# A change to a kernel

A Trainium2 kernel in Tile. Each change is traced through the code before it is run; then its result is given, and at the end why.

## The kernel

This version passes the check below. Parts that the changes do not touch are left out, as marked.

~~~python
from contextlib import ExitStack
import numpy as np
import concourse.bass as bass
import concourse.tile as tile
from concourse import mybir
from concourse.masks import make_identity
from concourse._compat import with_exitstack
F32 = mybir.dt.float32
I32 = mybir.dt.int32
AF = mybir.ActivationFunctionType
ALU = mybir.AluOpType
AX = mybir.AxisListType
P = 128
N = 256
D = 256
DC = 192
CW = 96
# ... lines 18 to 20 left out
KC = D // P
SUM_HIGH = 1e15
# ... lines 23 to 26 left out
    ("L0_xcond_ln2_w", D, P), ("L0_xcond_ln2_b", D, P), ("L0_xcond_g2_b", D, P), ("L0_xcond_b2_b", D, P),
    ("L0_xcond_ff_b1", 4 * D, P), ("L0_xcond_ca_lnc_w", D, P), ("L0_xcond_ca_lnc_b", D, P),
    ("L1_xcond_ln1_w", D, P), ("L1_xcond_ln1_b", D, P), ("L1_xcond_ln2_w", D, P), ("L1_xcond_ln2_b", D, P),
    ("L1_xcond_ln3_w", D, P), ("L1_xcond_ln3_b", D, P), ("L1_xcond_bmod", 6 * D, P), ("L1_xcond_b1", 4 * D, P),
    ("L1_xcond_bqkv", 2 * D, P), ("L1_xcond_bq", D, P), ("L1_xcond_bk", D, P),
]
@with_exitstack
# ... lines 34 to 40 stand in the diff
    work = ctx.enter_context(tc.tile_pool(name="work", bufs=2))
    stat = ctx.enter_context(tc.tile_pool(name="stat", bufs=4))
    psum = ctx.enter_context(tc.tile_pool(name="psum", bufs=1, space=bass.MemoryType.PSUM))
    banks = psum.tile([P, 8, 512], F32, name="banks")
    def bank(i, *inner):
        flat = banks[:, i, :]
# ... lines 47 to 60 stand in the diff
    }))
    ident = work.tile([P, P], F32, tag="ctx", name="ident")
    make_identity(nc, ident)
    neg_half = const.tile([P, NT], F32, name="neg_half")
    nc.gpsimd.memset(neg_half, -0.5)
    ones = const.tile([P, 1], F32, name="ones")
    nc.gpsimd.memset(ones, 1.0)
    fold = const.tile([P, 32], F32, name="fold")
    mask = const.tile([P, 6], F32, name="mask")
    rope = const.tile([P, 2, N], F32, name="rope")
    dram = ctx.enter_context(tc.tile_pool(name="dram", bufs=1, space=bass.MemoryType.DRAM))
    sums_seen = dram.tile([4 * NB, 4, 4, N], F32, name="sums_seen")
# ... lines 73 to 76 left out
    rows = work.tile([n_rows, P], F32, tag="m0", name="rows")
    cols = const.tile([P, n_rows], F32, name="cols")
    def column(name, c):
        r, _, w = row_of[name]
        return cols[0:w, r + c : r + c + 1]
# ... lines 82 to 86 left out
    cond = work.tile([NB, D], F32, tag="m1", name="cond")
# ... lines 88 to 95 left out
        for _ in range(n):
# ... lines 97 to 99 left out
    def condition():
# ... lines 101 to 111 left out
        pr = bank(4, n_rows)
# ... lines 113 to 115 left out
        w = wpool.tile([P, KC, 2, D], F32, tag="mod", name=f"mod_{name}", bufs=1)
# ... lines 117 to 123 left out
        addend = stat.tile([P, KC, NB], F32, tag="add", name=f"add_{name}", bufs=4)
# ... lines 125 to 143 left out
    def modulation_turned(name, at, w, *vectors):
# ... lines 145 to 150 left out
        flat = work.tile([32, 2 * D], F32, tag="m0", name=f"flat_{name}")
        nc.gpsimd.memset(flat, 0.0)
        nc.scalar.copy(flat[0:NB], pm)
        blocks = work.tile([32, 2 * KC, 4, 32], F32, tag="m1", name=f"blocks_{name}")
# ... lines 155 to 168 left out
        at = 2 * (i - 1) * D
# ... lines 170 to 176 left out
    def chunked(src, p=P):
# ... lines 178 to 182 left out
    def wtile(shape, tag, name, bufs=1):
        return wpool.tile(shape, F32, tag=tag, name=name, bufs=bufs)
    def load_layer0_attention(kind, part, between=None):
        halves = [slice(i * 512, (i + 1) * 512) for i in range(4)]
        wkv_src = chunked(a[f"{kind}_wkv"])
        w = {}
        if part in ("first", "last"):
            i = ("first", "last").index(part)
            wk, wq = (wtile([P, 2, 512], f"w{n}{i}", f"w{n}{i}_{kind}") for n in "kq")
# ... lines 192 to 197 left out
            w["wv"] = wtile([P, 2, H * 64], "wv", f"wv_{kind}")
# ... lines 199 to 208 left out
        w = wtile([P, KC, 3 * D], "wv", "wqkv_b")
# ... lines 210 to 216 left out
    def load_layer1_cross(part):
        if part != "early":
            return {}
        wqk = wtile([P, 2, 2, D], "wk0", "wqk_c")
        nc.sync.dma_start(out=wqk[:, 0], in_=chunked(a["L1_xcond_Wq"]))
        nc.sync.dma_start(out=wqk[:, 1], in_=chunked(a["Wk_filled"]))
        wv = wtile([P, 2, D], "wk1", "wv_c")
# ... lines 224 to 230 left out
    def load_ffn(w1n, w2n, b1n, b2n, key, part):
        if part in ("first", "last"):
            i = ("first", "last").index(part)
            w1 = wtile([P, KC, 2 * D], f"wq{i}", f"w1{i}_{key}")
# ... lines 235 to 242 left out
    def zero_values():
        for i in range(2):
            wide_v.append(work.tile([P, NT, 8, 64], F32, tag="v", name=f"wide_v{i}"))
# ... lines 246 to 298 left out
    def fetched_context(turned, name):
        raw = work.tile([P, 2, N], F32, tag="fetched", name=f"fetched_{name}")
        for g in range(4):
            tail = 4 + g % 2
            nc.sync.dma_start(
                out=raw[32 * g : 32 * g + 32],
# ... lines 305 to 312 stand in the diff
    ctx_tiles = {}
    def load_ctx(job):
        b, key = job["b"], job["key"]
        if job["layer"] == 0:
            t = work.tile([P, NT, DC], F32, tag="ctx", name=f"ctx_{key}")
            nc.sync.dma_start(out=t, in_=a["ctx_768"][b].rearrange("(t p) d -> p t d", p=P))
# ... lines 319 to 322 left out
    def prepare_moments(job):
        job["moments"] = moments(xs[job["b"]], job["key"])
    def prepare_norm(job):
        job["turned"] = turn(normalized(xs[job["b"]], job.pop("moments"), D, job["key"]), 4, job["key"])
        add_bias(job)
    def add_bias(job):
        x = xs[job["b"]]
        for t in range(NT):
            nc.gpsimd.tensor_tensor(x[:, t, :], x[:, t, :], job["phase"]["w"]["bo"], ALU.add)
    def context_moments(job):
        if job["cross"] and job["layer"] == 0:
            job["cmoments"] = moments(ctx_tiles[job["key"]], f"c{job['key']}")
    def prepare_context(job):
        if job["cross"] and job["layer"] == 0:
            key = job["key"]
            found = job.pop("cmoments")
            job["cturned"] = turn_context(normalized(ctx_tiles.pop(key), found, DC, f"c{key}"), f"c{key}")
    def prepare_fetch(job):
        job["hraw"] = fetched(job.pop("turned"), 4, job["key"])
        if "cturned" in job:
            job["craw"] = fetched_context(job.pop("cturned"), f"c{job['key']}")
# ... lines 344 to 353 stand in the diff
        elif job["layer"] == 0:
            job["kT"] = affine(
                job.pop("craw"), P,
                lambda c: column("L0_xcond_ca_lnc_w", c), lambda c: column("L0_xcond_ca_lnc_b", c),
                "cT", f"cT_{key}",
            )
    def layer0_values(job):
        w, key, kT = job["phase"]["w"], job["key"], job["kT"]
        job["v"] = work.tile([P, NT, H * 64], F32, tag="v", name=f"v_{key}")
        halves = [slice(half * 512, (half + 1) * 512) for half in range(2)]
        places = [[bank(6 - 2 * t + half, 512) for half in range(2)] for t in range(NT)]
        for t in range(NT):
            for pv, cut in zip(places[t], halves):
                for k in range(1 if job["cross"] else 2):
                    product(pv, kT[:, k, t * P : (t + 1) * P], w["wv"][:, k, cut], k == 0, k == 1)
        for t in range(NT if job["cross"] else 0):
            for g in range(2):
                for half, (pv, cut) in enumerate(zip(places[t], halves)):
                    r, m = slice(64 * half, 64 * half + 64), slice(64 * g, 64 * g + 64)
                    nc.tensor.matmul(
                        pv[m], kT[r, 1, t * P + 64 * g : t * P + 64 * g + 64], w["wv"][r, 1, cut],
                        start=False, stop=True,
                    )
        for t in range(NT):
            for pv, cut in zip(places[t], halves):
                nc.scalar.copy(job["v"][:, t, cut], pv)
    def layer1_values(job, at, t):
        w, kT = job["phase"]["w"], job["kT"]
        if t == 0:
            if not wide_v:
                zero_values()
            job["v"] = wide_v[job["index"] % 2]
        pv = bank(at, NT, D)[:, t, :]
        for k in range(2):
            product(pv, kT[:, k, t * P : (t + 1) * P], w["wv"][:, k, :], k == 0, k == 1)
        nc.vector.tensor_tensor(
            job["v"][:, t].rearrange("p q (r e) -> p q r e", e=16)[:, :, 0:4:3, :],
            pv.rearrange("p (q r e) -> p q r e", r=2, e=16),
            w["bv"].rearrange("p (q r e) -> p q r e", r=2, e=16), ALU.add,
        )
# ... lines 394 to 402 left out
    def stage_rotary(job, u, half, first_bank):
        w, key, cross = job["phase"]["w"], job["key"], job["cross"]
        at = (2 * (u % 2) + half) * P
# ... lines 406 to 426 left out
    def stage_a(job, c, at):
        w, key = job["phase"]["w"], job["key"]
        cut = slice(c * P, (c + 1) * P)
        pq = bank(at, 2, N)
        for s, (wt, src) in enumerate(((w["wq"], job["hT"]), (w["wk"], job["kT"]))):
            for k in range(2):
                product(pq[:, s, :], wt[:, k, cut], src[:, k, :], k == 0, k == 1)
        q = work.tile([P, N], F32, tag="ctx", name=f"q_{key}_{c}")
        nc.vector.tensor_scalar(q, pq[:, 0, :], w["bq"](c), None, ALU.add)
        k1 = work.tile([P, 2, N], F32, tag=("both", "squares")[c], name=f"k_{key}_{c}", bufs=1)
        nc.vector.scalar_tensor_tensor(
            k1, pq[:, 1:2, :].to_broadcast([P, 2, N]), w["bk"](c),
            mask[:, 0:2].rearrange("p (e o) -> p e o", o=1).to_broadcast([P, 2, N]), ALU.add, ALU.mult,
        )
        for e in range(2):
            job["qk"][2 * c + e] = (q, k1[:, e, :])
    def stage_s(job, u, at):
        key = job["key"]
        pair = job["qk"].pop(u)
# ... lines 446 to 459 left out
        for p in range(2):
            pr = work.tile([P, 2, NT, N], F32, tag="pr", name=f"pr_{key}_{u}_{p}", bufs=4)
            sc = banks[:, at + 2 * p : at + 2 * p + 2, :].rearrange("p h (t n) -> p h t n", n=N)
            parts = 2 if job["layer"] == 1 and u % 2 == 0 and p == 0 else 1
            for i in range(parts):
                one = slice(i, i + 1) if parts == 2 else slice(0, 2)
# ... lines 466 to 468 left out
    def stage_t(job, u, p):
        pr = job["pr"][u][p]
        if p == 0:
            job["both"] = work.tile([P, 4, N], F32, tag="both", name=f"both_{job['key']}_{u}", bufs=1)
        nc.vector.tensor_tensor(job["both"][:, 2 * p : 2 * p + 2, :], pr[:, :, 0, :], pr[:, :, 1, :], ALU.add)
    def stage_turn(job, u):
        job["squares"] = work.tile([P, 32, 32], F32, tag="squares", name=f"squares_{job['key']}_{u}", bufs=1)
# ... lines 476 to 482 left out
    def sum_up(job, at):
        key = job["key"]
        total = bank(at, 32)
        product(total, job.pop("rows").rearrange("p u b -> p (u b)"), fold, True, True)
        r = stat.tile([P, 32], F32, tag="inv32", name=f"inv_{key}", bufs=2)
        nc.vector.reciprocal(r, total)
        n = seen[0]
        seen[0] += 1
        nc.sync.dma_start(out=sums_seen[n].rearrange("u h (b i) -> (u h b) i", i=32), in_=r)
        spread = job["spread"] = work.tile([P, 4, N], F32, tag="spread", name=f"spread_{key}", bufs=1)
        for h in range(4):
            nc.sync.dma_start(
                out=spread[32 * h : 32 * h + 32], in_=sums_seen[n][:, h, :].partition_broadcast(32)
            )
    def scale(job):
        spread = job.pop("spread")
        for u in range(4):
            part = job["raw"][u]
            nc.gpsimd.tensor_tensor(part, part, spread[:, u : u + 1, :].to_broadcast([P, 2, N]), ALU.mult)
            job["parts"].append(part)
    def layer0_sums(job, u, at):
        key, v, prs = job["key"], job["v"], job["pr"].pop(u)
        o = bank(at, 2, N)
        for half in range(2):
            for t in range(NT):
                for h in range(4):
                    col = (4 * u + h) * 64 + 32 * half
                    nc.tensor.matmul(
                        o[32 * h : 32 * h + 32, half, :], v[:, t, col : col + 32], prs[h // 2][:, h % 2, t, :],
                        start=(t == 0), stop=(t == NT - 1),
                    )
        if u % 2 == 0:
            job["halves"].append(work.tile([P, 4, N], F32, tag="part", name=f"raw_{key}_{u}", bufs=4))
        raw = job["halves"][-1][:, 2 * (u % 2) : 2 * (u % 2) + 2, :]
        nc.scalar.copy(raw, o)
        job["raw"].append(raw)
    def layer1_sums(job, c, e, at):
        key, v, prs = job["key"], job["v"], job["pr"].pop(2 * c + e)
        o = bank(at, N)
        for t in range(NT):
            for h in range(4):
                nc.tensor.matmul(
                    o[32 * h : 32 * h + 32], v[:, t, 4 * c + h, 32 * e : 32 * e + 32],
# ... lines 526 to 532 stand in the diff
            nc.scalar.activation(raw, o, AF.Copy, scale=mask[:, 0:1])
        else:
            nc.vector.scalar_tensor_tensor(raw, o, mask[:, 1:2], raw, ALU.mult, ALU.add)
        eighth = mask[:, 4 - 2 * e + c : 5 - 2 * e + c]
        if c == 0 and e == 0:
            nc.scalar.activation(sums, o, AF.Copy, scale=eighth)
        else:
            nc.vector.scalar_tensor_tensor(sums, o, eighth, sums, ALU.mult, ALU.add)
    seen = [0]
    def normalize(job):
        key, r = job["key"], job.pop("sums")
        nc.vector.reciprocal(r, r)
        n = seen[0]
        seen[0] += 1
        for h in range(4):
            nc.sync.dma_start(out=sums_seen[n, h], in_=r[32 * h : 32 * h + 32 : 8, :])
        part = job["parts"][0]
        spread = work.tile([P, 4, N], F32, tag="spread", name=f"spread_{key}", bufs=1)
# ... lines 551 to 571 stand in the diff
        folded = ph["folded"] = {2: b[0][0], 5: b[1][1]}
        for m, x, y, op in ((1, b[0][0], b[1][1], ALU.add), (3, b[0][1], b[1][1], ALU.subtract),
                            (4, b[1][0], b[0][0], ALU.subtract), (6, b[0][0], b[0][1], ALU.add),
                            (7, b[1][0], b[1][1], ALU.add)):
            if ph["kind"] == "attn":
                folded[m] = wtile([P, 4, P], "folded", f"folded_w_{m}", 5)
            elif m == 7:
                folded[m] = work.tile([P, 4, P], F32, tag="cT", name=f"folded_w_{m}")
            else:
                folded[m] = work.tile([P, 4, P], F32, tag="qk", name=f"folded_w_{m}", bufs=4)
            (nc.gpsimd if ph["kind"] == "attn" else nc.vector).tensor_tensor(folded[m], x, y, op)
    def fold_inner(job, eng, *which):
        a = [[job["halves"][k][:, :, t * P : (t + 1) * P] for k in range(2)] for t in range(2)]
        folded = job.setdefault("folded", {3: a[0][0], 4: a[1][1]})
        sums = {5: (a[0][0], a[0][1], ALU.add), 2: (a[1][0], a[1][1], ALU.add), 1: (a[0][0], a[1][1], ALU.add),
                7: (a[0][1], a[1][1], ALU.subtract), 6: (a[1][0], a[0][0], ALU.subtract)}
# ... lines 588 to 600 stand in the diff
        outer = blocks[:, 0:4:3, :]
        nc.vector.tensor_tensor(outer, outer, first[:, 0:2, :], ALU.subtract)
        nc.vector.tensor_tensor(blocks[:, 1:3, :], first[:, 0:2, :], blocks[:, 1:3, :], ALU.add)
        square = x.rearrange("p t (n i) -> p t n i", i=P)
# ... lines 605 to 611 stand in the diff
    def finish(job, at, tiles=(0, 1)):
        b, key, w = job["b"], job["key"], job["phase"]["w"]
        wt = w["wo"]
        n = 2 * len(job["parts"])
        py = bank(at, NT, D)
        for t in tiles:
            for c in range(n):
                product(
                    py[:, t, :], job["parts"][c // 2][:, c % 2, t * P : (t + 1) * P], wt[:, c, :],
                    c == 0, c == n - 1,
                )
        if tiles[-1] == 0:
            return
# ... lines 625 to 642 stand in the diff
        total = const.tile([1, 1], F32, name="total")
        nc.vector.tensor_tensor(total, both[:, 0:1], both[:, 1:2], ALU.add)
        nc.vector.tensor_scalar(flag, total, -1.0, 2.0 * P, ALU.mult, ALU.add)
    phases = [
        {"layer": 0, "kind": "attn", "cross": False, "load": lambda part: load_layer0_attention("sa", part, load_first),
         "mod_load": lambda: layer0_modulation(1, lambda: load_x(0))},
        {"layer": 0, "kind": "attn", "cross": True, "load": lambda part: load_layer0_attention("ca", part), "mod_load": None},
        {"layer": 0, "kind": "ffn", "cross": False, "mod_load": lambda: layer0_modulation(2),
         "load": lambda part: load_ffn("L0_xcond_ff_w1", "L0_xcond_ff_w2", "L0_xcond_ff_b1", "L0_xcond_ff_b2", "a", part)},
        {"layer": 1, "kind": "attn", "cross": False, "load": load_layer1_self, "mod_load": lambda: layer1_modulation(1)},
        {"layer": 1, "kind": "attn", "cross": True, "load": load_layer1_cross, "mod_load": lambda: layer1_modulation(2)},
        {"layer": 1, "kind": "ffn", "cross": False, "mod_load": lambda: layer1_modulation(3),
         "load": lambda part: load_ffn("L1_xcond_W1", "L1_xcond_W2", "L1_xcond_b1", "L1_xcond_b2", "b", part)},
    ]
    def load_first():
# ... lines 658 to 661 left out
        for dst, name in ((fold, "fold"), (mask, "mask")):
            nc.sync.dma_start(out=dst, in_=a[name])
    def load_phase(p, part):
        ph = phases[p]
        if part == "early" and ph["layer"] == 0 and p > 0:
            ph["make_mod"] = ph["mod_load"]() if ph["mod_load"] else lambda at: phases[p - 1]["mod"]
        ph.setdefault("w", {}).update(ph["load"](part))
    jobs, steps = [], []
    for p, ph in enumerate(phases):
# ... lines 671 to 676 left out
    def attention(i, layer):
        if i < len(steps):
            j, s = steps[i]
            if jobs[j]["kind"] == "attn" and jobs[j]["layer"] == layer:
                return jobs[j], s
        return None
    def scores(i):
# ... lines 684 to 690 left out
        then = attention(i + 1, 0)
# ... lines 692 to 699 left out
    for part in ("first", "last", "early"):
# ... lines 701 to 703 left out
    pr = condition()
# ... lines 705 to 707 left out
    xh = normalized(xs[0], found, D, "first")
    phases[0]["mod"] = phases[0]["make_mod"](3)
    for c in range(KC):
        for t in range(NT):
            nc.tensor.transpose(
                jobs[0]["hraw"][:, c, t * P : (t + 1) * P], xh[:, t, c * P : (c + 1) * P], ident
            )
    idle_products(3)
    prepare_input(jobs[0])
    for e in range(2):
        for half in range(2):
            rotary((jobs[0], 0), e, half)
        if e == 0:
            prepare_moments(jobs[1])
    layer0_values(jobs[0])
    scores(0)
    prepare_norm(jobs[1])
    prepare_fetch(jobs[1])
    add_bias(jobs[0])
    prepare_moments(jobs[2])
    prepare_norm(jobs[2])
    prepare_input(jobs[1])
    for i, (j, s) in enumerate(steps):
        job = jobs[j]
# ... lines 732 to 743 stand in the diff
                    load_phase(job["p"] + 1, part)
        leaving = layer0 and not ffn and job["b"] == NB - 1
        if layer0 and not ffn and job["b"] == NB - 2 and s == 1:
            load_phase(job["p"] + 1, "values")
        if leaving and s == 0:
# ... lines 749 to 802 stand in the diff
            rotary(then, 0, 0)
            stage_t(job, 2 * s + 1, 0)
            rotary(then, 0, 1)
            if late is not None and s == 1 and then:
                fold_inner(late, nc.gpsimd, 7, 6)
            if late is not None and s == 0:
                sum_up(late, 6)
            if make_mod:
                make_mod["mod"] = make_mod["make_mod"](6)
            stage_t(job, 2 * s + 1, 1)
            rotary(then, 1, 0)
            rotary(then, 1, 1)
            if leaving and s == 0:
                load_phase(job["p"] + 1, "last")
            for e in range(2):
                layer0_sums(job, 2 * s + e, 4 + e if then else e)
            stage_reduce(job, 2 * s)
            stage_turn(job, 2 * s + 1)
# ... lines 821 to 827 stand in the diff
                scale(late)
                if nxt["kind"] == "attn":
                    fold_inner(late, nc.gpsimd, 5, 2, 1)
            if nxt["kind"] == "attn" and s == 0:
                layer0_values(nxt)
            if s == 0:
                prepare_moments(third)
                context_moments(third)
                prepare_fetch(after)
            else:
# ... lines 838 to 843 stand in the diff
            then = attention(i + 1, 1)
            at = 4 * s
            if s == 0:
                prepare_fetch(after)
            if then:
                stage_a(then[0], then[1], at)
            for e in range(2):
                layer1_sums(job, s, e, at + 2 + e)
                if s == 1:
                    finish(prev, at + 1, (e,))
                elif nxt["kind"] == "attn":
                    layer1_values(nxt, at + 1, e)
            if s == 0 and prev["kind"] == "attn":
                normalize(prev)
            if s == 0:
                prepare_moments(third)
# ... lines 860 to 872 stand in the diff
    NB = a["x"].shape[0]
    assert NB >= 2
    const = ctx.enter_context(tc.tile_pool(name="const", bufs=1))
    resid = ctx.enter_context(tc.tile_pool(name="resid", bufs=1))
    wpool = ctx.enter_context(tc.tile_pool(name="wpool", bufs=2))
    work = ctx.enter_context(tc.tile_pool(name="work", bufs=2))
    stat = ctx.enter_context(tc.tile_pool(name="stat", bufs=4))
    psum = ctx.enter_context(tc.tile_pool(name="psum", bufs=3, space=bass.MemoryType.PSUM))
# ... lines 881 to 883 left out
    def evacuate(dst, src):
        flip[0] ^= 1
        if flip[0]:
            nc.scalar.copy(dst, src)
        else:
            nc.vector.tensor_copy(dst, src)
    ident = const.tile([P, P], F32, name="ident")
    make_identity(nc, ident)
    swap = const.tile([P, P], F32, name="swap")
# ... lines 893 to 916 left out
        for key, src in (
            ("q1", a["L1_xcond_bqkv"][0:D]), ("k1", a["L1_xcond_bqkv"][D : 2 * D]),
            ("q2", a["L1_xcond_bq"]), ("k2", a["L1_xcond_bk"]),
        ):
# ... lines 921 to 925 left out
    def column(name, c):
        r, _, w = row_of[name]
        return cols[0:w, r + c : r + c + 1]
# ... lines 929 to 938 left out
    for s, src in enumerate((cond, silu)):
# ... lines 940 to 942 left out
    pr = ps([P, n_rows], "p_rows")
# ... lines 944 to 946 left out
        w = wpool.tile([P, KC, 2, D], F32, tag="mod", name=f"mod_{name}", bufs=1)
# ... lines 948 to 950 left out
    def modulation(name, which, w, ln_w, ln_b, shift_b, scale_b):
# ... lines 952 to 961 left out
        for m in range(KC):
            one = stat.tile([P, NB], F32, tag="one", name=f"one_{name}_{m}")
# ... lines 964 to 976 left out
        at = 2 * (i - 1) * D
# ... lines 978 to 991 left out
    def chunked(src, p=P):
# ... lines 993 to 997 left out
    def wtile(shape, tag, name):
        return wpool.tile(shape, F32, tag=tag, name=name)
    def load_layer0_attention(kind):
# ... lines 1001 to 1005 left out
        for half in range(2):
            cut = slice(half * 512, (half + 1) * 512)
            nc.sync.dma_start(out=wq[:, :, cut], in_=chunked(a[pre + "wq"])[:, :, cut])
            nc.sync.dma_start(out=wkv[:, :, cut], in_=chunked(a[pre + "wkv"], kp)[:, :, cut])
            cut = slice(1024 + half * 512, 1024 + (half + 1) * 512)
# ... lines 1011 to 1045 left out
    def load_ffn(w1n, w2n, b1n, b2n, key):
        w1 = wtile([P, KC, 4 * D], "wq", f"w1_{key}")
# ... lines 1048 to 1068 left out
    def transposed(src, cw, name):
        pt = ps([cw, 2, N], f"p_{name}")
# ... lines 1071 to 1076 left out
    def affine(pt, cw, scale, bias, tag, name):
        dst = work.tile([cw, 2, N], F32, tag=tag, name=name)
        nc.scalar.activation(dst[:, 0, :], pt[:, 0, :], AF.Identity, bias=bias(0), scale=scale(0))
        nc.vector.tensor_scalar(dst[:, 1, :], pt[:, 1, :], scale(1), bias(1), ALU.mult, ALU.add)
        return dst
# ... lines 1082 to 1085 left out
        ctx_tiles[job["key"]] = t
    def prepare(job):
        b, key, w = job["b"], job["key"], job["phase"]["w"]
# ... lines 1089 to 1099 left out
        if job["cross"]:
            kp = CW
            src = ctx_tiles.pop(key)
            if job["layer"] == 0:
                pt = transposed(normalized(src, DC, f"c{key}"), CW, f"cT_{key}")
# ... lines 1105 to 1138 left out
        w, key = job["phase"]["w"], job["key"]
        pq = ps([P, 2, N], f"p_qk_{key}_{chunk}")
        for s, (wt, src) in enumerate(((w["wq"], job["hT"]), (w["wk"], job["kT"]))):
# ... lines 1142 to 1147 left out
    def stage_a(job, u):
        key = job["key"]
        if job["layer"] == 0:
            pq = project(job, u)
            plain = work.tile([P, 2, N], F32, tag="plain", name=f"plain_{key}_{u}")
            nc.scalar.copy(plain, pq)
            pw = ps([P, 2, N], f"p_sw_{key}_{u}")
            nc.tensor.matmul(pw, swap, plain, start=True, stop=True)
            turned = work.tile([P, 2, N], F32, tag="turned", name=f"turned_{key}_{u}")
            nc.gpsimd.tensor_tensor(turned, plain, rope[:, 0], ALU.mult)
            qk = work.tile([P, 2, N], F32, tag="qk", name=f"qk_{key}_{u}", bufs=4)
            nc.vector.tensor_tensor(qk, pw, rope[:, 1], ALU.mult)
            nc.gpsimd.tensor_tensor(qk, qk, turned, ALU.add)
            job["qk"][u] = (qk, 0, 64)
        elif u % 2 == 0:
            chunk = u // 2
            qb, kb = (head_rows[n] + chunk for n in job["phase"]["w"]["bias"])
            pq = project(job, chunk)
            qk = work.tile([P, 2, N], F32, tag="qk", name=f"qk_{key}_{u}", bufs=4)
            nc.vector.tensor_scalar(qk[:, 0, :], pq[:, 0, :], cols[:, qb : qb + 1], 0.25, ALU.add, ALU.mult)
            nc.scalar.activation(qk[:, 1, :], pq[:, 1, :], AF.Identity, bias=cols[:, kb : kb + 1])
            job["qk"][u] = (qk, 0, 16)
            job["qk"][u + 1] = (qk, 64, 16)
    def stage_s(job, u):
        key = job["key"]
        qk, at, hd = job["qk"].pop(u)
        step = 64 if job["layer"] == 0 else 32
        pr = work.tile([P, 2, NT, N], F32, tag="pr", name=f"pr_{key}_{u}", bufs=3)
# ... lines 1176 to 1194 left out
    def stage_t(job, u):
        key = job["key"]
        pr, inv = job["soft"].pop(u)
        prTs = []
        for j in range(2):
            pt = psum.tile([P, 2, N], F32, tag="t", name=f"p_t_{key}_{u}_{j}", bufs=2)
# ... lines 1201 to 1209 left out
    def stage_o(job, u):
        key = job["key"]
# ... lines 1212 to 1225 left out
        if u % units == 0:
            job["o"].append(work.tile([P, NT, 2 * units * hd], F32, tag="o", name=f"o_{key}_{u}", bufs=3))
        dst = job["o"][-1][:, :, (u % units) * 2 * hd : (u % units + 1) * 2 * hd]
# ... lines 1229 to 1233 left out
        b, key = job["b"], job["key"]
        py = ps([P, NT, D], f"p_y_{key}")
# ... lines 1236 to 1242 left out
    def finish_attention(job):
        key = job["key"]
        n = 8 if job["layer"] == 0 else 2
        parts = []
        for i in range(n // 2):
            src = job["o"][i // 2][:, :, (i % 2) * 2 * P : (i % 2 + 1) * 2 * P]
            oT = work.tile([P, 2, N], F32, tag="part", name=f"oT_{key}_{i}", bufs=6)
# ... lines 1250 to 1252 left out
    def ffn_hidden(job, u):
        w, key = job["phase"]["w"], job["key"]
        ph = ps([P, 2, N], f"p_h_{key}_{u}")
        g = work.tile([P, 2, N], F32, tag="part", name=f"g_{key}_{u}", bufs=6)
        for c in range(2):
            for k in range(KC):
                nc.tensor.matmul(
                    ph[:, c, :], w["w1"][:, k, (2 * u + c) * P : (2 * u + c + 1) * P], job["hT"][:, k, :],
                    start=(k == 0), stop=(k == KC - 1),
                )
        for c in range(2):
            nc.scalar.activation(g[:, c, :], ph[:, c, :], AF.Gelu, bias=column(w["b1"], 2 * u + c))
        job["parts"].append(g)
    def finish(job):
        if job["kind"] == "ffn":
            add_to_x(job, job["parts"], job["phase"]["w"]["w2"], 8)
        else:
            finish_attention(job)
        if job["last"]:
            nc.sync.dma_start(out=out[job["b"]].rearrange("(t p) d -> p t d", p=P), in_=xs[job["b"]])
    phases = [
# ... lines 1274 to 1283 left out
    def load_phase(p):
        ph = phases[p]
        make_mod = ph["mod_load"]() if ph["mod_load"] else None
        ph["w"] = ph["load"]()
        ph["mod"] = make_mod() if make_mod else phases[p - 1]["mod"]
    jobs, units = [], []
    for p, ph in enumerate(phases):
# ... lines 1291 to 1296 left out
    def ahead(i, stage):
# ... lines 1298 to 1316 left out
        job = jobs[j]
# ... lines 1318 to 1364 left out
def kernel(**inputs):
# ... lines 1366 to 1369 left out
    for kind in ("sa", "ca"):
# ... lines 1371 to 1384 left out
    with tile.TileContext(nc) as tc:
        with tc.tile_pool(name="verdict", bufs=1) as verdict:
# ... lines 1387 to 1392 left out
~~~

## The check

Each version is built for the chip and then run in the instruction-level simulator with its race detector on. The run must end, and the outputs must be finite and agree with the reference within bounds. A version can fail by a data race, a semaphore race, a deadlock, NaN or inf, wrong values, a read of memory that it has not written, or a refusal by the build. The simulator fills memory that was never written with NaN and refuses most reads of bytes that still belong to an earlier tile. Tile gives a tile its slot at its first write; tiles of one tag take their slots in the order in which the code first writes them, while other ready work may be reordered; a deadlock over slots is found when the kernel is built.

## Change 1, to the kernel above

~~~diff
--- before.py
+++ after.py
@@ -34,7 +34,7 @@
 def fast(ctx: ExitStack, tc: tile.TileContext, a: dict, out: bass.AP, flag):
     nc = tc.nc
     NB = a["x"].shape[0]
-    assert NB >= 11
+    assert NB >= 8 and NB % 2 == 0
     const = ctx.enter_context(tc.tile_pool(name="const", bufs=1))
     resid = ctx.enter_context(tc.tile_pool(name="resid", bufs=1))
     wpool = ctx.enter_context(tc.tile_pool(name="wpool", bufs=2))
@@ -47,14 +47,10 @@
         if len(inner) == 1:
             return flat[:, 0 : inner[0]]
         return flat[:, 0 : inner[0] * inner[1]].rearrange("p (a n) -> p a n", n=inner[1])
-    turn_of_ffn = [1]
-    def next_bank():
-        turn_of_ffn[0] = (turn_of_ffn[0] + 1) % 8
-        return turn_of_ffn[0]
-    def product(out, lhsT, rhs, start, stop):
+    def product(out, lhsT, rhs, start, stop, read_between=False):
         for g in range(4):
             cut = slice(32 * g, 32 * g + 32)
-            nc.tensor.matmul(out[cut], lhsT[:, cut], rhs, start=start, stop=stop)
+            nc.tensor.matmul(out[cut], lhsT[:, cut], rhs, start=start, stop=stop, skip_group_check=read_between)
     ctx.enter_context(tc.manual_schedule(engines={
         mybir.EngineType.PE, mybir.EngineType.DVE, mybir.EngineType.Activation, mybir.EngineType.Pool,
         mybir.EngineType.SP,
@@ -305,8 +301,8 @@
                 in_=turned[:, g : tail + 1 : tail - g].rearrange("i m t a j -> i m (t a j)"),
             )
         return raw
-    def affine(pt, cw, scale, bias, tag, name, eng=nc.gpsimd):
-        dst = work.tile([cw, 2, N], F32, tag=tag, name=name)
+    def affine(pt, cw, scale, bias, tag, name, eng=nc.gpsimd, into=None):
+        dst = work.tile([cw, 2, N], F32, tag=tag, name=name) if into is None else into
         nc.scalar.activation(dst[:, 0, :], pt[:, 0, :], AF.Identity, bias=bias(0), scale=scale(0))
         eng.tensor_scalar(dst[:, 1, :], pt[:, 1, :], scale(1), bias(1), ALU.mult, ALU.add)
         return dst
@@ -344,10 +340,17 @@
     def prepare_input(job):
         b, key = job["b"], job["key"]
         factor, addend = job["phase"]["mod"]
+        into = None
+        if job["kind"] == "ffn":
+            if b % 2 == 0:
+                job["pair"] = work.tile([P, KC, 2, N], F32, tag="v", name=f"hT_{key}")
+            else:
+                job["pair"] = jobs[job["index"] - 1]["pair"]
+            into = job["pair"][:, :, b % 2, :]
         job["hT"] = hT = affine(
             job.pop("hraw"), P,
             lambda c: factor[:, c, b : b + 1], lambda c: addend[:, c, b : b + 1], "hT", f"hT_{key}",
-            nc.vector if b == 0 and job["p"] == 0 else nc.gpsimd,
+            nc.vector if b == 0 and job["p"] == 0 else nc.gpsimd, into,
         )
         if not job["cross"]:
             job["kT"] = hT
@@ -526,7 +529,7 @@
                     prs[h // 2][:, h % 2, t, :], start=(t == 0), stop=(t == NT - 1),
                 )
         if c == 0 and e == 0:
-            job["parts"].append(work.tile([P, 4, N], F32, tag="part", name=f"oT_{key}", bufs=4)[:, 0:2, :])
+            job["parts"].append(work.tile([P, 2, N], F32, tag=f"m{job['b'] % 2}", name=f"oT_{key}"))
             job["sums"] = work.tile([P, N], F32, tag="inv", name=f"sums_{key}")
         raw, sums = job["parts"][0][:, c, :], job["sums"]
         if e == 0:
@@ -551,21 +554,111 @@
         for c in range(2):
             nc.vector.stream_shuffle(spread[:, c, :], r, [16 + 8 * c] * 16 + [8 * c] * 16)
             nc.gpsimd.tensor_tensor(part[:, c, :], part[:, c, :], spread[:, c, :], ALU.mult)
-    def ffn_hidden(job, u):
-        w, key = job["phase"]["w"], job["key"]
-        ph = bank(next_bank(), 2, N)
-        if u % 2 == 0:
-            job["halves"].append(work.tile([P, 4, N], F32, tag="part", name=f"g_{key}_{u}", bufs=4))
-        g = job["halves"][-1][:, 2 * (u % 2) : 2 * (u % 2) + 2, :]
-        for c in range(2):
-            for k in range(KC):
+    def split_weights(ph):
+        w = ph["w"]
+        a = [[w[f"w1{j}"][:, k, :] for k in range(2)] for j in range(2)]
+        if ph["layer"] == 0:
+            s12, s34 = wtile([P, 2, 512], "wk0", "split_a0"), wtile([P, 2, 512], "wk1", "split_a1")
+        else:
+            both = wtile([P, 4, 512], "wv", "split_b")
+            s12, s34 = both[:, 0:2], both[:, 2:4]
+        s1, s2, s3, s4 = ph["split"] = s12[:, 0], s12[:, 1], s34[:, 0], s34[:, 1]
+        nc.gpsimd.tensor_tensor(s1, a[1][0], a[1][1], ALU.add)
+        nc.gpsimd.tensor_tensor(s2, s1, a[0][0], ALU.subtract)
+        nc.gpsimd.tensor_tensor(s3, a[0][0], a[1][0], ALU.subtract)
+        nc.gpsimd.tensor_tensor(s4, a[0][1], s2, ALU.subtract)
+    def input_blocks(job):
+        return [[job["pair"][:, k, :, t * P : (t + 1) * P] for t in range(2)] for k in range(2)]
+    def split_input(job, part):
+        b = input_blocks(job)
+        t = work.tile([P, 2, 2, P], F32, tag="hT", name=f"split_{job['key']}_{part}")
+        job.setdefault("split", []).extend((t[:, 0], t[:, 1]))
+        t1, t2, *_ = job["split"]
+        if part == 0:
+            nc.gpsimd.tensor_tensor(t1, b[0][1], b[0][0], ALU.subtract)
+            nc.gpsimd.tensor_tensor(t2, b[1][1], t1, ALU.subtract)
+        else:
+            nc.gpsimd.tensor_tensor(t[:, 0], b[1][1], b[0][1], ALU.subtract)
+            nc.gpsimd.tensor_tensor(t[:, 1], b[1][0], t2, ALU.subtract)
+    def gelu(job, j, cut, src=None):
+        dst = job["halves"][j]
+        for i in range(4):
+            nc.scalar.activation(
+                dst[:, i, cut], dst[:, i, cut] if src is None else src[:, i, :], AF.Gelu,
+                bias=column(job["phase"]["w"]["b1"], 4 * j + i),
+            )
+    every_token, first_half, second_half = slice(0, N), slice(0, P), slice(P, N)
+    def ffn_hidden(job, q):
+        key, ph, mate = job["key"], job["phase"], jobs[job["index"] + 1]
+        a = [[ph["w"][f"w1{j}"][:, k, :] for k in range(2)] for j in range(2)]
+        b = input_blocks(job)
+        s1, s2, s3, s4 = ph["split"]
+        odd = job["b"] // 2 % 2
+        before = jobs[job["index"] - 1]
+        pending = (jobs[job["index"] - 2], before) if before["kind"] == "ffn" else None
+        main, other, side = (2 + 2 * odd, 4 - 2 * odd, 6)
+        def flat(at):
+            return banks[:, at : at + 2, :].rearrange("p b (i n) -> p (b i) n", i=2)
+        def parted(at):
+            return banks[:, at : at + 2, :].rearrange("p b (i e n) -> p (b i) e n", i=2, e=2)
+        def block(at, left, right, start):
+            for i in range(4):
                 product(
-                    ph[:, c, :], w[f"w1{u // 2}"][:, k, (2 * (u % 2) + c) * P : (2 * (u % 2) + c + 1) * P], job["hT"][:, k, :],
-                    k == 0, k == KC - 1,
+                    banks[:, at + i // 2, i % 2 * N : i % 2 * N + N].rearrange("p (e n) -> p e n", e=2),
+                    left[:, i * P : (i + 1) * P], right, start and i % 2 == 0, True, True,
                 )
-        for c in range(2):
-            nc.scalar.activation(g[:, c, :], ph[:, c, :], AF.Gelu, bias=column(w["b1"], 2 * u + c))
-        job["parts"].append(g)
+        def join(j, t, at, kept):
+            for e, one in enumerate((job, mate)):
+                for half in range(len(kept)):
+                    n = 4 // len(kept)
+                    nc.vector.tensor_tensor(
+                        one["halves"][j][:, n * half : n * half + n, t * P : (t + 1) * P],
+                        parted(at)[:, n * half : n * half + n, e, :], kept[half][:, :, e, :], ALU.add,
+                    )
+        def kept(tag, n):
+            t = work.tile([P, 4, 2, P], F32, tag=tag, name=f"kept_{key}_{n}", bufs=1)
+            nc.scalar.copy(t.rearrange("p i e n -> p i (e n)"), flat(main))
+            return [t]
+        if q == 0:
+            for one in (job, mate):
+                one["halves"] = [
+                    work.tile([P, 4, N], F32, tag=("pr", "part")[odd], name=f"g_{one['key']}_{j}", bufs=4)
+                    for j in range(2)
+                ]
+            block(main, a[0][0], b[0][0], True)
+            first = kept("both", 0)
+            block(side, s1, job["split"][0], True)
+            block(other, a[0][1], b[1][0], True)
+            join(0, 0, other, first)
+            if pending:
+                gelu(pending[0], 0, every_token)
+        elif q == 1:
+            block(main, s2, job["split"][1], False)
+            job["second"] = kept("squares", 1)
+            if pending:
+                gelu(pending[1], 0, every_token)
+        elif q == 3:
+            block(main, s3, job["split"][2], False)
+            third = []
+            for half in range(2):
+                t = work.tile([P, 2, 2, P], F32, tag="m0", name=f"kept_{key}_2{half}")
+                nc.scalar.copy(
+                    t.rearrange("p i e n -> p i (e n)"), flat(main)[:, 2 * half : 2 * half + 2, :]
+                )
+                third.append(t)
+            join(1, 1, side, third)
+            for one in (job, mate):
+                gelu(one, 1, second_half)
+        elif q == 5:
+            block(side, s4, b[1][1], False)
+            join(0, 1, side, job.pop("second"))
+        elif q == 6:
+            block(main, a[1][1], job["split"][3], False)
+            for e, one in enumerate((job, mate)):
+                if mate is jobs[-1]:
+                    gelu(one, 0, every_token)
+                gelu(one, 1, first_half, parted(main)[:, :, e, :])
+                one["parts"] = [h[:, 2 * i : 2 * i + 2, :] for h in one["halves"] for i in range(2)]
     def fold_weights(ph):
         w = ph["w"]["wo"]
         b = [[w[:, 4 * k : 4 * k + 4, n * P : (n + 1) * P] for n in range(2)] for k in range(2)]
@@ -588,13 +681,12 @@
         for m in which:
             folded[m] = work.tile([P, 4, P], F32, tag="folded", name=f"folded_{job['key']}_{m}", bufs=5)
             eng.tensor_tensor(folded[m], *sums[m])
-    def finish_folded(job, at):
+    def finish_folded(job, at, order):
         x, weights, hidden = xs[job["b"]], job["phase"]["folded"], job.pop("folded")
-        hurry = len(at) == 3
-        first, second, third = (bank(i, 4, P) for i in (at if hurry else (*at, at[1])))
+        first, second = (bank(i, 4, P) for i in at)
         places = {5: first[:, 0], 2: first[:, 1], 4: first[:, 2], 3: first[:, 3],
-                  1: third[:, 0], 7: second[:, 1], 6: second[:, 2]}
-        for m in (3, 6, 4, 5, 2, 1, 7) if hurry else places:
+                  1: second[:, 0], 7: second[:, 1], 6: second[:, 2]}
+        for m in order:
             for c in range(4):
                 product(places[m], hidden[m][:, c, :], weights[m][:, c, :], c == 0, c == 3)
         blocks = x.rearrange("p t (n i) -> p (t n) i", i=P)
@@ -605,7 +697,7 @@
         nc.vector.tensor_tensor(
             square, first[:, 2:4, :].unsqueeze(1).to_broadcast([P, 2, 2, P]), square, ALU.add
         )
-        nc.vector.tensor_tensor(outer, third[:, 0:1, :].to_broadcast([P, 2, P]), outer, ALU.add)
+        nc.vector.tensor_tensor(outer, second[:, 0:1, :].to_broadcast([P, 2, P]), outer, ALU.add)
         nc.vector.tensor_tensor(outer, second[:, 1:3, :], outer, ALU.add)
         if job["last"]:
             nc.sync.dma_start(out=out[job["b"]].rearrange("(t p) d -> p t d", p=P), in_=x)
@@ -625,18 +717,25 @@
         nc.vector.tensor_tensor(xs[b], py, xs[b], ALU.add)
     within = const.tile([P, 2], F32, name="within")
     def look_outside():
-        worst = const.tile([P, 2], F32, name="worst")
-        every = wtile([P, 4 * NB * 16 * N // P], "wv", "every")
-        nc.sync.dma_start(out=every, in_=sums_seen.rearrange("(p n) h r q -> p (n h r q)", p=4 * NB)
-                          .rearrange("p (s m) -> (p s) m", s=P // (4 * NB)))
+        worst = const.tile([P, 4], F32, name="worst")
+        m = 4 * NB * 16 * N // P // 2
+        seen_rows = sums_seen.rearrange("(p n) h r q -> p (n h r q)", p=4 * NB).rearrange(
+            "p (s m) -> (p s) m", s=P // (4 * NB)
+        )
+        every = [wtile([P, m], f"wk{i}", f"every{i}") for i in range(2)]
+        for i in range(2):
+            nc.sync.dma_start(out=every[i], in_=seen_rows[:, i * m : (i + 1) * m])
         return worst, every
     def judge(worst, every):
-        nc.vector.tensor_reduce(worst[:, 0:1], every, AX.X, ALU.add)
-        nc.vector.tensor_reduce(worst[:, 1:2], every, AX.X, ALU.min)
+        for i in range(2):
+            nc.vector.tensor_reduce(worst[:, i : i + 1], every[i], AX.X, ALU.add)
+            nc.vector.tensor_reduce(worst[:, 2 + i : 3 + i], every[i], AX.X, ALU.min)
+        nc.vector.tensor_tensor(worst[:, 0:1], worst[:, 0:1], worst[:, 1:2], ALU.add)
+        nc.vector.tensor_tensor(worst[:, 2:3], worst[:, 2:3], worst[:, 3:4], ALU.min)
         nc.vector.tensor_scalar(within[:, 0:1], worst[:, 0:1], SUM_HIGH, None, ALU.is_le)
-        nc.vector.tensor_scalar(within[:, 1:2], worst[:, 1:2], 1.0 / SUM_HIGH, None, ALU.is_ge)
+        nc.vector.tensor_scalar(within[:, 1:2], worst[:, 2:3], 1.0 / SUM_HIGH, None, ALU.is_ge)
     def count_outside():
-        pw = bank(next_bank(), 2)[0:1]
+        pw = bank(7, 2)[0:1]
         nc.tensor.matmul(pw, ones, within, start=True, stop=True)
         both = const.tile([1, 2], F32, name="both")
         nc.vector.tensor_copy(both, pw)
@@ -732,12 +831,12 @@
         ffn, layer0 = job["kind"] == "ffn", job["layer"] == 0
         prev = jobs[j - 1] if j else None
         nxt, after, third = (jobs[j + n] if j + n < len(jobs) else None for n in (1, 2, 3))
-        late = prev if not ffn else jobs[j - 2] if prev["kind"] == "ffn" else None
+        late = prev if not ffn else jobs[j - 3] if job["b"] == 2 else None
         if late is not None and (late["kind"] == "ffn" or late["layer"] == 1):
             late = None
         make_mod = None
         more = job["p"] + 1 < len(phases)
-        if s == 1 and job["b"] == (3 if ffn else 1) and more:
+        if s == 1 and job["b"] == (5 if ffn else 1) and more:
             load_phase(job["p"] + 1, "early")
             if job["layer"] == 1:
                 for part in ("first", "last"):
@@ -749,54 +848,67 @@
             load_phase(job["p"] + 1, "first")
         if layer0 and not ffn and s == 1 and job["b"] == 2:
             make_mod = phases[job["p"] + 1]
-        if ffn and layer0 and job["b"] in (2, 5, 8):
-            at = phases[3 + job["b"] // 3]
+        if ffn and layer0 and job["b"] in (2, 4, 6):
+            at = phases[2 + job["b"] // 2]
             if s == 0:
                 at["make_mod"] = at["mod_load"]()
-            if s == 3:
+            if s == 2:
                 make_mod = at
-        if ffn and layer0 and job["b"] in (3, 6, 9) and s == 3:
-            at = phases[2 + job["b"] // 3]
+        if ffn and layer0 and job["b"] in (3, 5, 7) and s == 3:
+            at = phases[2 + job["b"] // 2]
             at["mod"] = at["mod"]()
         for job_ahead, layer in ((third, 0), (after, 1)):
             if s == 0 and job_ahead is not None and job_ahead["cross"] and job_ahead["layer"] == layer:
                 load_ctx(job_ahead)
         if ffn:
-            ffn_hidden(job, s)
-            if s == 1 and prev["kind"] == "attn" and layer0:
-                sum_up(prev, next_bank())
-            if s == 2 and prev["kind"] == "attn" and not layer0:
-                finish(prev, next_bank())
-            if prev["kind"] == "ffn":
-                if s == 0:
-                    fold_inner(prev, nc.vector, 5, 2, 1, 7, 6)
-                if s == 2:
-                    finish_folded(prev, (next_bank(), next_bank()))
-            then = attention(i + 2, 1)
-            if s == 2 and then:
-                stage_a(then[0], 0, next_bank())
-            if s == 0 and prev["kind"] == "attn" and prev["layer"] == 1:
-                normalize(prev)
-            if late is not None and s == 3:
-                finish(late, next_bank())
-            if s == 2 and then:
+            q = s + 4 * (job["b"] % 2)
+            one = job if q < 4 else prev
+            before = jobs[one["index"] - 1]
+            previous = before["kind"] == "ffn"
+            if q in (0, 4) and third is not None:
+                prepare_moments(third)
+            if q == 0 and after is not None or q == 3:
+                ahead = after if q == 0 else jobs[j + 3] if j + 3 < len(jobs) else None
+                if ahead is not None:
+                    prepare_fetch(ahead)
+            then = attention(i + 3, 1)
+            if q == 5 and then:
+                stage_a(then[0], 0, 3)
                 for t in range(NT):
-                    layer1_values(then[0], next_bank(), t)
+                    layer1_values(then[0], 2 - t, t)
+            ffn_hidden(one, q)
+            if previous:
+                if q in (0, 3):
+                    folding = jobs[one["index"] - (2 if q == 0 else 1)]
+                    fold_inner(folding, nc.vector, 2, 1, 6)
+                    fold_inner(folding, nc.gpsimd, 7, 5)
+                if q in (2, 4):
+                    finish_folded(jobs[one["index"] - (2 if q == 2 else 1)], (0, 1), (4, 3, 2, 5, 1, 6, 7))
+            else:
+                if q == 0 and before["layer"] == 1:
+                    normalize(before)
+                if q == 1 and layer0:
+                    sum_up(before, 0)
+                if q == 2 and not layer0:
+                    finish(before, 0)
+                if q == 3:
+                    fold_weights(job["phase"])
+            if late is not None and q == 1:
+                finish(late, 1)
             if make_mod:
-                make_mod["mod"] = make_mod["make_mod"](next_bank())
-            if s == 1 and after is not None:
-                prepare_fetch(after)
-            if s == 1 and third is not None:
-                prepare_moments(third)
+                make_mod["mod"] = make_mod["make_mod"](5 - 2 * (job["b"] // 2 % 2))
+            if q in (1, 5) and third is not None:
                 prepare_norm(third)
-            if s == 1 and prev["kind"] == "attn":
-                fold_weights(job["phase"])
-            if s == 3 and after is not None:
+            if q in (2, 4) and after is not None:
                 prepare_input(after)
-            if s == 3 and prev["kind"] == "attn" and layer0:
-                scale(prev)
+            if q in (5, 6) and nxt is not None and nxt["kind"] == "ffn":
+                split_input(nxt, q - 5)
+            if q == 6 and not previous and layer0:
+                scale(before)
         elif layer0:
             then = attention(i + 1, 0)
+            if leaving and s == 1 and nxt["kind"] == "ffn":
+                split_weights(nxt["phase"])
             stage_t(job, 2 * s, 0)
             stage_t(job, 2 * s, 1)
             stage_turn(job, 2 * s)
@@ -821,7 +933,7 @@
             stage_reduce(job, 2 * s + 1)
             if late is not None and s == 1:
                 if then:
-                    finish_folded(late, (4, 5))
+                    finish_folded(late, (4, 5), (5, 2, 4, 3, 1, 7, 6))
                 else:
                     finish(late, 7)
             if late is not None and s == 0:
@@ -838,6 +950,9 @@
                 prepare_norm(third)
                 prepare_context(third)
                 prepare_input(after)
+                if nxt["kind"] == "ffn":
+                    for part in range(2):
+                        split_input(nxt, part)
                 if job["b"] == 0:
                     fold_weights(job["phase"])
         else:
@@ -860,13 +975,25 @@
             else:
                 prepare_norm(third)
                 prepare_input(after)
+                if job["cross"] and job["b"] == 4:
+                    split_weights(phases[job["p"] + 1])
+                if nxt["kind"] == "ffn":
+                    for part in range(2):
+                        split_input(nxt, part)
+            if job["p"] == 3 and job["b"] == 0:
+                gelu(jobs[j - 1 - s], 0, every_token)
+            if job["p"] == 3 and job["b"] == 1 and s == 0:
+                finish(jobs[j - 3], at + 1)
         scores(i + 1)
-        if job["last"] and s == 0 and job["b"] in (2, 6):
-            seen_sums = look_outside() if job["b"] == 2 else count_outside()
-        if job["last"] and s == 3 and job["b"] == 3:
+        if job["last"] and s == 0 and job["b"] == 2:
+            seen_sums = look_outside()
+        if job["last"] and s == 2 and job["b"] == 5:
             judge(*seen_sums)
-    fold_inner(jobs[-1], nc.vector, 6, 5, 2, 1, 7)
-    finish_folded(jobs[-1], (1, 2, 3))
+        if job["last"] and s == 3 and job["b"] == 7:
+            count_outside()
+    for n in (2, 1):
+        fold_inner(jobs[-n], nc.vector, 2, 1, 6, 5, 7)
+        finish_folded(jobs[-n], (2 * n - 4 + 4 * (n == 1), 2 * n - 3 + 4 * (n == 1)), (4, 3, 2, 5, 1, 6, 7))
 @with_exitstack
 def general(ctx: ExitStack, tc: tile.TileContext, a: dict, out: bass.AP):
     nc = tc.nc
~~~

### Trace

1. Hunks in order.
- Assert: NB at least 8 and even.
- `next_bank` removed; `product` gains `skip_group_check`.
- `affine` gains `into`; FFN inputs go in pairs to a tag "v" tile [P,2,2,256].
- `oT` moves from "part" to "m0"/"m1".
- `ffn_hidden` becomes a seven-product scheme on banks 2 to 7, tags "wk0", "wk1", "wv", "hT", "both", "squares", "m0", "pr", "part".
- `finish_folded` takes two banks and an order.
- `every` splits over "wk0"/"wk1"; `count_outside` uses bank 7.
- Step loop: `late`, load times, modulation, an FFN schedule by q, split calls, pending `gelu`, new tail.

2. Algebra. Write A11=a[0][0], A12=a[0][1], A21=a[1][0], A22=a[1][1]. Then s1=A21+A22, s2=s1−A11, s3=A11−A21, s4=A12−s2; t1=B12−B11, t2=B22−t1, t3=B22−B12, t4=B21−t2. C11=A11B11+A12B21 is `join(0, 0, other, first)`. Main after q=1 holds U2=P1+s2·t2, after q=3 U3=U2+s3·t3. C22=U3+s1·t1 is `join(1, 1, side, third)`. C12=U2+s1·t1+s4·B22 is the q=5 join. C21=U3+A22(B21−t2) is main at q=6. These are the Winograd identities.

3. Written-bits. `block` sets `start and i % 2 == 0`. The Trainium skill, PSUM — Partial Sum Buffer, states that a first matmul clears the bits of the whole bank on its quadrants, and that later ones overwrite where the bit is clear. So i=0 clears bank `at`, i=1 overwrites columns 256 to 511, and i=2, 3 repeat that one bank up. Does another start hit main or side between q=0 and q=6? `finish_folded`, `sum_up` and `finish` use banks 0 and 1 inside the FFN. `make_mod` gets 5 for b=2 (odd=1: 5−2=3), so the value is 3, then 5 for b=4 and 3 for b=6. For odd=1 main is 4,5 and other 2,3; for odd=0 main is 2,3 and other 4,5. It lands in `other`, idle after q=0. Its full bank use is left out.

4. `stage_a(then[0], 0, 3)` and `layer1_values` on banks 2 and 1 fire at q=5 of the last layer-0 pair: i+3 from b odd, s=1 is s=0 of the next job. The pair starts at b=NB−2. If (NB−2)//2 is even, main is banks 2,3 and U3 would be overwritten before q=6; if odd, main is 4,5. NB is not printed; the old assert gives NB≥11 and `s=P // (4 * NB)` must fill 128 rows, which gives NB=16 (32 also divides). Then b=14 gives 7, odd=1, main 4,5. Banks 2,3 are free. The same branch's t=1 values use bank 1, whose `finish_folded` ran at q=4.

5. `count_outside` on bank 7 at b=7, s=3, which is q=7. Side's last read is the q=5 join and the next pair restarts it at q=0. No open sum is lost.

6. Pipeline indices, j the job. Fetch: q=0 fetches j+1 (mate), q=3 fetches j+3 counted from the even job. Input: q=2 prepares j+2; q=4, at the odd job, prepares its `after`, even+3. Which fetch serves even+2? With even job E: q=0 calls `prepare_fetch(after)`, and `after` is jobs[j+2], since `nxt, after, third` are n=1,2,3. So q=0 fetches E+2, q=2 inputs E+2, q=3 fetches E+3. Norms: q=1 gives E+3 before its fetch; q=4 moments and q=5 norm give E+4 for the next pair's q=0. Input of E+3 comes at q=4. Splits of `nxt`=E+2 at q=5, 6 find both halves of its pair written. Entering the phase, the last attention job inputs E+1 at s=1 before splitting E, and norms E+2. Leaving, the odd last job supplied inputs for the next two jobs and the norm of the third. The chain is whole.

7. Layer-0 `late`. For attention job after attention job nothing changes. Job E=0 of the FFN runs `sum_up(before, 0)` at q=1 and `scale(before)` at q=6. At b=2, `late`=jobs[j−3] is that last attention job, finished at q=1. Its norm is far ahead. Its `raw` tiles hold two of four "part" slots; pair 0 uses "pr", pair 1 uses "part" and writes at q=0.

8. Slot question for "part" at pair 1. At q=0 `join(0, 0, ...)` first writes `halves[0]` of both jobs: two slots. The `halves[1]` tiles are first written at q=3, after `finish(late, 1)` at q=1. The two other slots belonged to job NB−2 of the attention, finished during job NB−1 at s=1 by `finish(late, 7)`. The tiles are created in order job0, job1, mate0, mate1 and written in order 0, 0, 1, 1; slots go at first write, so four suffice.

9. Slot lifetime of halves. The `halves[0]` of pair k are gelu'd in pair k+1 and the pair is folded there, finished at q=2 and q=4, released before pair k+2 writes. `gelu(pending[0], 0, ...)` at q=0 sits in `ffn_hidden` before `fold_inner`; the mate's comes at q=1, its fold at q=3. The last layer-0 pair has odd=1, so it holds "part", not the "pr" that `scores` needs, and `oT` has left "part". Job p=3, b=0 runs `gelu` on j−1 at s=0 and j−2 at s=1. `finish(jobs[j - 3], at + 1)` at b=1, s=0 handles job NB−2. Job NB−1 is `prev` of b=0, finished at s=1 after its gelu at s=0. Both have `parts` set, n=8, and `w["wo"]` as before. Bank 1 at s=0 holds values read earlier in program order. Job NB−2's x is next normed much later.

10. Small tags. "m0" (2 slots): `third` takes both at q=3. The last layer-1 `oT` has b=15, tag "m1"; b=14 on "m0" was finished earlier. At the last layer-0 pair no `oT` exists yet. `flat` on "m0" comes at q=2, and `at["mod"]()` at q=7; whether `flat` is still read there is left out. "both": kept at q=0, released by the join; `k1` at q=5 follows. "squares": `second` lives q=1 to q=5, and `stage_a` chunk 0 uses "both". "hT": two split tiles hold both slots from q=5/6 to the next q=1 and q=6. Split part 0 at q=5 reuses the slot freed at q=1; part 1 at q=6 follows the q=6 block.

11. The boundary for "hT". Entering the layer-0 FFN, FFN inputs go to "v", so "hT" holds only the last attention job, whose rotary is done; two splits fit in turn. Leaving it, in the last pair q=2 runs `prepare_input` for attention job 0 on "hT": part 0's slot was freed at q=1, so it fits. At q=4 attention job 1 needs another. Part 1 (t3, t4) is read until q=6, and job 0's hT is read by `stage_a` at q=5 and by chunk 1 later. The ScalarE `affine` write at q=4 waits for the q=6 PE block. Under `manual_schedule` the engines keep code order. Does that block need later ScalarE work? q=5's `stage_a` and values read job 0's hT, written at q=2, and banks cleared by DVE; `block(side, s4, ...)` waits for the q=3 join; q=6 waits for the q=3 copies. All of these precede the stalled write. GpSimd's half stalls too, and `prepare_norm` at q=5 may queue behind it, but no PE work follows from it before q=6 in the printed lines. The stall resolves without a cycle.

12. Tag "v": pairs alternate in two slots. At entry pair 0 is written during attention job NB−2, s=1, while v of NB−2 and NB−1 hold both slots; NB−2's sums precede that write, so it frees. At exit `zero_values` at q=5 needs two slots on an unseen engine while the last pair is read by the q=5 block; how it writes is left out. Entering the layer-1 FFN, `wide_v` holds both "v" slots until jobs 14 and 15 sum; pair 0 is written at job 14, s=1, after its sums, freeing slot 0. Pair 1 follows at q=2.

13. Weights: `split_b` on "wv" would wait for the cross value weights only if those were "wv"; they are "wk1". `every` on "wk0/1" at FFN b=2 is free, 8 bytes×256 = m=1024 floats. Space growth is small: "v" is 8 KiB already.

14. Weighing. Arithmetic, banks and job order close for NB=16. The riskiest access is `zero_values` and the q=4 "hT" write at the phase exit, which could form a slot cycle; the printed lines show the releasing matmuls depend only on earlier work. The forecast is a pass, with a build-time deadlock the next most likely.

Verdict before the run: it passes the check (chance of passing: 62 in 100).

### Result

The version passed the check. It also gave the right result on a Trainium2 chip.

## Why change 1 passed

A near version deadlocked:

~~~text
DeadlockException: Deadlock detected!
Tile split_5_0_1_31845 (needed by I-31846, InstTensorTensor from kernel.py::581) is waiting for a slot of tag 'm1' of pool 'work' (bufs=2); all of that tag's slots are held by oT_4_15_31715, split_5_0_0_31842.
If the tiles on a line above must be live at the same time, raise bufs= for their tag or give some of them another tag.
  line 1512, in kernel: with tile.TileContext(nc) as tc:
~~~

From that version to this one:

~~~diff
--- before.py
+++ after.py
@@ -572,5 +572,5 @@
     def split_input(job, part):
         b = input_blocks(job)
-        t = work.tile([P, 2, 2, P], F32, tag="m1", name=f"split_{job['key']}_{part}")
+        t = work.tile([P, 2, 2, P], F32, tag="hT", name=f"split_{job['key']}_{part}")
         job.setdefault("split", []).extend((t[:, 0], t[:, 1]))
         t1, t2, *_ = job["split"]
~~~

The tightest place is the entry into the layer-1 FFN. At s=1 of the last cross-attention job, `split_input(nxt, part)` runs for both parts, and the two tiles must be live together, because part 1 reads `t2` of part 0. That takes both slots of a `bufs=2` tag.

The near version put them on "m1". This change also puts `oT` on `f"m{job['b'] % 2}"`, so b=15 holds an "m1" slot. The message names exactly this: `split_5_0_1_31845` waits while `oT_4_15_31715` and `split_5_0_0_31842` hold both slots. `oT_4_15` is freed only by `finish(before, 0)` at q=2, which needs the GpSimd multiply in `normalize(before)` at q=0. Under `tc.manual_schedule` that multiply likely queues behind the stalled GpSimd subtraction. `split_5_0_0` cannot go first, since the stalled part reads it.

The rule comes from the message and the code: tiles of one tag that are live at once must fit in `bufs`. Tile found the cycle while building, so no program existed.

The line `tag="hT"` keeps this version right. FFN inputs go through `into` to "v" and take no "hT" slot. The last attention job's `hT` is last read by `stage_a` at s=0, before the splits at s=1, so both slots are free.

The trace in hindsight. Steps 10 and 11 decided it by counting "hT" slots, but step 11 checked only the layer-0 boundaries, not the layer-1 FFN entry where the near version deadlocked.

Step 3, "`make_mod` gets 5 for b=2": it is 3, corrected in place. Step 6, "the odd last job supplied inputs for the next two jobs": the even job supplies one at q=2, the odd job one at q=4. Step 6, "q=0 fetches j+1 (mate)": it fetches `after`, which is j+2, corrected in place. Step 13, "8 bytes×256 = m=1024": 8×256 is 2048; m = 64·16·256/128/2 = 1024.

NB=16 in step 4 was inferred; `oT_4_15` supports it. Steps 3, 10 and 12 rested on left-out lines (`make_mod` banks, `flat`, `zero_values`). The pass settles those doubts and the q=4 "hT" stall.

To carry over. When new tiles borrow an existing pool tag, count the tiles of that tag live at every phase boundary, the previous phase's unfinished tiles included. Check that each holder's release does not queue behind the write that waits for its slot.
